# A change to a kernel

A Trainium2 kernel in Tile for eight cores. Each change is traced through the code before it is run; then its result is given, and at the end why.

## The inputs

From the reference program:

~~~python
kernel_name = 'mk_conv_preact_d1_conv_nchw512_r2_c320a2'
_drawn_inputs = setup_float32
def setup_float32(seed: int=0):
    np.random.seed(seed)
    _w = jnp.asarray
    def _rec_inputs():
        import jax
        import jax.numpy as jnp
        _gk = jax.random.key(0)
        x = -9.26e-05 + 0.9999 * jax.random.normal(jax.random.fold_in(_gk, 1), (32, 256, 48, 48), jnp.float32)
        return x
    x = _rec_inputs()
    def _L0_conv_setup():
        import jax, jax.numpy as jnp
        import numpy as np
        K = 3
        M = 4
        key = jax.random.key(0)
        ks = jax.random.split(key, 10)
        N, C, H, W = (32, 256, 48, 48)
        Cm = C // M
        P = 256
        sc = 0.05
        x = jax.random.normal(ks[0], (N, C, H, W), jnp.float32)
        Wc = jax.random.normal(ks[1], (Cm, C), jnp.float32) * sc
        bc = jax.random.normal(ks[2], (Cm,), jnp.float32) * sc
        Wkk = jax.random.normal(ks[3], (K * K,), jnp.float32) * sc
        bkk = jax.random.normal(ks[4], (K * K,), jnp.float32) * sc
        Wck = jax.random.normal(ks[5], (Cm, 2), jnp.float32) * sc
        bck = jax.random.normal(ks[6], (Cm,), jnp.float32) * sc
        b_ad = jax.random.normal(ks[7], (Cm,), jnp.float32) * sc
        Wf = jax.random.normal(ks[8], (P, Cm), jnp.float32) * sc
        bf = jax.random.normal(ks[9], (P,), jnp.float32) * sc
        return {'x': x, 'Wc': Wc, 'bc': bc, 'Wkk': Wkk, 'bkk': bkk, 'Wck': Wck, 'bck': bck, 'b_ad': b_ad, 'Wf': Wf, 'bf': bf}
    _L0_conv_all = _L0_conv_setup()
    _L0_conv_in = {k: v for k, v in _L0_conv_all.items() if k in ('Wc', 'bc', 'Wkk', 'bkk', 'Wck', 'bck', 'b_ad', 'Wf', 'bf')}
    del _L0_conv_all
    return {'x': x, 'L0_conv_Wc': _L0_conv_in['Wc'], 'L0_conv_bc': _L0_conv_in['bc'], 'L0_conv_Wkk': _L0_conv_in['Wkk'], 'L0_conv_bkk': _L0_conv_in['bkk'], 'L0_conv_Wck': _L0_conv_in['Wck'], 'L0_conv_bck': _L0_conv_in['bck'], 'L0_conv_b_ad': _L0_conv_in['b_ad'], 'L0_conv_Wf': _L0_conv_in['Wf'], 'L0_conv_bf': _L0_conv_in['bf']}
def setup_float32(seed=0):
    import zlib
    import numpy as np
    out = dict(_drawn_inputs(seed))
    spreads = {}
    factors = {'L0_conv_bc': 4.168,
     'L0_conv_Wkk': 64.0,
     'L0_conv_bkk': 8.0,
     'L0_conv_b_ad': 8.0,
     'L0_conv_bf': 4.329}
    for name, (base, spread) in spreads.items():
        noise = np.random.default_rng([zlib.crc32(name.encode()), seed]).standard_normal(out[name].shape)
        drawn = base * np.exp(spread * noise) if base else spread * noise
        out[name] = jnp.asarray(drawn.astype(out[name].dtype))
    for name, factor in factors.items():
        out[name] = (out[name] * factor).astype(out[name].dtype)
    return out
def setup_inputs():
    return {k: jnp.asarray(v).astype(jnp.bfloat16) for k, v in setup_float32(0).items()}
~~~

## The kernel

This version passes the check below.

~~~python
import ml_dtypes
import numpy as np
from concourse import mybir
from concourse.libnrt import (
    PhysicalAddress,
    get_dma_mask_from_physical,
    logical_to_physical_core_id,
)
BF = mybir.dt.bfloat16
F32 = mybir.dt.float32
ACT = mybir.ActivationFunctionType
ALU = mybir.AluOpType
AX = mybir.AxisListType
N_ARMS = 512
HW = 2304
W = 48
PR = 16
NP = 3
PN = PR * W
F_ROWS = [(0, 5), (5, 10), (10, 16), (16, 26), (26, 32), (32, 42), (42, 48)]
C_ROWS = [0, 10, 18, 26, 34, 42, 50]
NC = 6
SEGS = [[(0, 8), (8, 16), (16, 32), (32, 48)]] + 3 * [[(0, 16), (16, 32), (32, 48)]]
ENGINES_PER_SEND = 8
ORDER = (1, 4, 2, 5, 3, 6, 7)
def input_shard_spec():
    return {"x": (("core_a", "core_b", "hbm"), None, None, None)}
def _route(arm, rank):
    logical = arm.logical - arm.logical % 8 + rank
    phys = logical_to_physical_core_id(logical, arm.node_id_4, trn_type="TRN2")
    pa = PhysicalAddress.from_phys(phys, node_id=arm.node_id_4)
    mask = get_dma_mask_from_physical(arm.pa.phys, phys)
    if mask == 0xFFFF:
        mask = 0xFF00 if arm.logical % 8 == 3 else 0x00FF
    assert bin(mask).count("1") == ENGINES_PER_SEND
    return pa, mask
class Exchange:
    def __init__(self, tc, cc, land):
        self.tc, self.cc, self.land = tc, cc, land
        self.used = 0
        self.handed = {}
        self.arrived = {}
    def slot(self, p, k):
        tiles = self.land[p]
        return tiles[k % len(tiles)]
    def needs_credit(self, p, k):
        return k >= 2
    def groups(self, k, a):
        return tuple((p,) for p in ORDER) if k % 2 == 0 else ((1, 4), (2, 5), (3, 6, 7))
    def sem(self):
        self.used += 1
        return self.cc.sems[self.used - 1]
    def step(self, k, src, peers, part, credits=(), first=False):
        cc = self.cc
        view = lambda t: t[:, 2 * W * part[0] : 2 * W * part[1]]
        for group in self.groups(k, part[0]):
            key = (k % 2, part[0], group)
            if key not in self.arrived:
                self.arrived[key] = self.sem()
        arrived = {p: (group, self.arrived[k % 2, part[0], group]) for group in self.groups(k, part[0]) for p in group}
        for _, kk in credits:
            if kk not in self.handed:
                self.handed[kk] = self.sem()
        for arm in self.tc.SwitchCoreId([mybir.EngineType.Pool], n=N_ARMS):
            r = arm.logical % 8
            if r == 0:
                if first:
                    cc.wait_entry_barrier(synchronizes=[t[:] for ts in self.land.values() for t in ts])
                for q, kk in credits:
                    pa, mask = _route(arm, q)
                    cc.remote_sem_update(
                        self.handed[kk],
                        pid=pa.pnc,
                        routing_id=pa.rid,
                        dma_engine_mask=mask,
                        release=[self.slot(q, kk)[:]],
                    )
                for group in self.groups(k, part[0]):
                    cc.wait_inc(
                        arrived[group[0]][1],
                        ENGINES_PER_SEND * len(group),
                        acquire=[view(self.slot(p, k)) for p in group],
                    )
            elif r in peers:
                pa, mask = _route(arm, 0)
                if self.needs_credit(r, k) and part[0] == 0:
                    cc.wait_inc(self.handed[k], ENGINES_PER_SEND, block_collective=True)
                cc.remote_dma(
                    view(self.slot(r, k)),
                    view(src),
                    remote_sem=arrived[r][1],
                    pid=pa.pnc,
                    routing_id=pa.rid,
                    dma_engine_mask=mask,
                )
def kernel(tc, ins, outs):
    with tc.manual_schedule():
        _kernel(tc, ins, outs)
def _kernel(tc, ins, outs):
    nc = tc.nc
    x, out = ins["x"], outs[0]
    xv = x.rearrange("n (p g) h w -> n p g (h w)", g=2)
    ov = out.rearrange("n (p g) h w -> n p g (h w)", g=2)
    ident_c = nc.inline_tensor(np.eye(128, dtype=ml_dtypes.bfloat16), name="c_ident")
    group_c = nc.inline_tensor(
        np.kron(np.eye(32), np.full((4, 4), 1.0 / (8 * HW))).astype(np.float32), name="c_group"
    )
    floor_c = nc.inline_tensor(np.array([[0.0]] * 10 + [[1.0]], dtype=np.float32), name="c_floor")
    with (
        tc.sbuf_pool(name="const", bufs=1) as cp,
        tc.sbuf_pool(name="landing", bufs=1) as lp,
        tc.sbuf_pool(name="work", bufs=2) as wp,
        tc.psum_pool(name="ps_f", bufs=2) as pf,
        tc.psum_pool(name="ps_y", bufs=2) as py,
        tc.psum_pool(name="ps_o", bufs=2) as po,
        tc.psum_pool(name="ps_s", bufs=2) as ps,
    ):
        xt = [cp.tile([128, 2 * HW], BF, name=f"xt{k}") for k in range(4)]
        def seg(t, a, b):
            return t[:, 2 * W * a : 2 * W * b].rearrange("p (g n) -> p g n", g=2)
        def load(k, queue=None, **kw):
            for a, b in SEGS[k]:
                eng = queue or (nc.scalar if (k, a) == (0, 8) else nc.sync)
                mid = 40 if (k, a) == (0, 32) else b
                for lo, hi in ((a, mid), (mid, b)):
                    if lo < hi:
                        dst = seg(xt[k], a, b)[:, :, (lo - a) * W : (hi - a) * W]
                        eng.dma_start(out=dst, in_=xv[k][:, :, lo * W : hi * W], **kw)
        load(0)
        col = lambda name: ins[name].rearrange("(p o) -> p o", o=1)
        row = lambda name: ins[name].rearrange("(o f) -> o f", o=1)
        ident = cp.tile([128, 128], BF, name="ident")
        group = cp.tile([128, 128], F32, name="group")
        wc = cp.tile([64, 256], BF, name="wc")
        wf = cp.tile([128, 2, 2, 64], BF, name="wf")
        bf_col = cp.tile([128, 2], BF, name="bf_col")
        wck = cp.tile([64, 2], BF, name="wck")
        cols = cp.tile([64, 2], BF, name="cols")
        brow = cp.tile([1, 128], BF, name="brow")
        ones10 = cp.tile([1, 11], BF, name="ones10")
        floor = cp.tile([11, 1], F32, name="floor")
        sel = cp.tile([11, 9], BF, name="sel")
        wsel = cp.tile([64, 2, 11], BF, name="wsel")
        nc.gpsimd.dma_start(out=ident[:], in_=ident_c[:, :])
        warm = cp.tile([1, 1], F32, name="warm")
        nc.vector.memset(warm[:], 0.0)
        nc.scalar.activation(warm[:], warm[:], ACT.Sqrt)
        nc.scalar.dma_start(out=wc[:], in_=ins["L0_conv_Wc"][:, :])
        nc.scalar.dma_start(out=group[:], in_=group_c[:, :])
        for d in range(2):
            nc.sync.dma_start(out=wf[:, :, d, :], in_=ins["L0_conv_Wf"].rearrange("(p g) c -> p g c", g=2))
        nc.sync.dma_start(out=bf_col[:], in_=ins["L0_conv_bf"].rearrange("(p g) -> p g", g=2))
        nc.gpsimd.dma_start(out=wck[:], in_=ins["L0_conv_Wck"][:, :])
        nc.gpsimd.dma_start(out=cols[:, 1:2], in_=col("L0_conv_bck"))
        nc.gpsimd.dma_start(out=sel[0:9, :], in_=ident_c[0:9, 0:9])
        nc.gpsimd.dma_start(out=sel[9:10, :], in_=row("L0_conv_Wkk"))
        nc.gpsimd.dma_start(out=sel[10:11, :], in_=row("L0_conv_bkk"))
        nc.gpsimd.dma_start(out=brow[:, 0:64], in_=row("L0_conv_bc"))
        nc.gpsimd.dma_start(out=brow[:, 64:128], in_=row("L0_conv_bc"))
        nc.gpsimd.dma_start(out=floor[:], in_=floor_c[:, :])
        nc.gpsimd.memset(wsel[:], 0.0)
        nc.gpsimd.tensor_copy(wsel[:, 0, 0:9], wck[:, 1:2].to_broadcast([64, 9]))
        nc.gpsimd.tensor_copy(wsel[:, 0, 9:11], wck[:, 0:1].to_broadcast([64, 2]))
        pid_pool = nc.gpsimd.partition_id()
        nc.gpsimd.tensor_copy(wsel[:, 1, 10:11], cols[:, 1:2])
        nc.gpsimd.dma_start(out=cols[:, 0:1], in_=col("L0_conv_b_ad"))
        dummy = cp.tile([128, 512], BF, name="dummy")
        nc.vector.memset(dummy[:], 0.0)
        one = cp.tile([1, 1], BF, name="one")
        nc.vector.memset(one[:], 1.0)
        nc.vector.memset(ones10[:, 0:10], 1.0)
        nc.vector.memset(ones10[:, 10:11], 0.0)
        fpad = [cp.tile([128, 50, 50], BF, name=f"fpad{i}") for i in range(2)]
        wds = [cp.tile([128, 3, 128], BF, name=f"wd{i}") for i in range(2)]
        vvs = [cp.tile([128, 2, 11], BF, name=f"vv{i}") for i in range(2)]
        mvs = [cp.tile([128, 6, 2], F32, name=f"mv{i}") for i in range(2)]
        for t in fpad:
            nc.vector.memset(t[0:64, 0:50:49, :], 0.0)
            nc.vector.memset(t[64:128, 48:50, :], 0.0)
            nc.vector.memset(t[:, :, 0:50:49], 0.0)
        for t in wds:
            nc.vector.memset(t[64:128, :, 64:128], 0.0)
        for t in vvs:
            nc.vector.memset(t[:, :, 10:11], 0.0)
        for t in mvs:
            nc.vector.memset(t[:], 0.0)
        def warm_pe(n):
            pt = py.tile([128, 512], F32, name="py")
            for _ in range(n):
                nc.tensor.matmul(pt[:, 0:480], lhsT=dummy[:, 0:128], rhs=dummy[:, 0:480], start=True, stop=True)
        wct = cp.tile([128, 2, 2, 64], BF, name="wct")
        wft = cp.tile([128, 2, 128], BF, name="wft")
        fbias = cp.tile([128, 2], F32, name="fbias")
        rml = cp.tile([11, 3, 2, 64], BF, name="rml")
        rmu = cp.tile([11, 3, 64], BF, name="rmu")
        def setup_in():
            pt = po.tile([128, 2, 64], BF, name="po")
            wcv = wc[:].rearrange("o (p g) -> o g p", g=2)
            for g in range(2):
                nc.tensor.transpose(pt[:, g, :], wcv[:, g, :], ident[0:64, 0:64])
            nc.scalar.copy(wct[:], pt[:].unsqueeze(2).to_broadcast([128, 2, 2, 64]))
        def setup_dyn():
            pw = po.tile([11, 2, 64], F32, name="po")
            for j in range(2):
                nc.tensor.matmul(pw[:, j, :], lhsT=wsel[:, j, :], rhs=ident[0:64, 0:64], start=True, stop=True)
            w01 = cp.tile([11, 2, 64], F32, name="w01")
            nc.scalar.copy(w01[:], pw[:])
            tmp = cp.tile([11, 9, 64], F32, name="rtmp")
            nc.gpsimd.tensor_tensor(
                tmp[:],
                sel[:].unsqueeze(2).to_broadcast([11, 9, 64]),
                w01[:, 0:1, :].to_broadcast([11, 9, 64]),
                op=ALU.mult,
            )
            for dst, t0 in ((rml[:, :, 0, :], 0), (rml[:, :, 1, :], 6), (rmu[:], 3)):
                nc.gpsimd.tensor_tensor(
                    dst, tmp[:, t0 : t0 + 3, :], w01[:, 1:2, :].to_broadcast([11, 3, 64]), op=ALU.add
                )
        def setup_out():
            pt = py.tile([128, 2, 128], BF, name="py")
            for g in range(2):
                nc.tensor.transpose(pt[:, g, :], wf[:, g, :, :].rearrange("p d c -> p (d c)"), ident[:])
            return pt
        def setup_fbias():
            pt = po.tile([128, 2], F32, name="po")
            for g in range(2):
                nc.tensor.matmul(pt[:, g : g + 1], lhsT=wft[0:64, g, :], rhs=cols[:, 0:1], start=True, stop=True)
            nc.vector.tensor_tensor(fbias[:], pt[:], bf_col[:], op=ALU.add)
        land = {
            p: [lp.tile([128, 2 * HW], BF, name=f"land{p}_{i}") for i in range(2)]
            for p in range(1, 8)
        }
        class Image:
            def __init__(self, k):
                self.k, self.t = k, xt[k]
                self.fp, self.wd, self.vv, self.mv = fpad[k % 2], wds[k % 2], vvs[k % 2], mvs[k % 2]
                self.m1 = wp.tile([128, NP, 2, 384], BF, name="m1", bufs=1)
                self.mt = wp.tile([128, 6 * 336], BF, name="mt", bufs=1)
                self.ps = None
                self.slots = 0
                self.pf = {}
                self.py = {}
            def rows(self, a, b):
                for sa, sb in SEGS[self.k]:
                    lo, hi = max(a, sa), min(b, sb)
                    if lo < hi:
                        yield lo, hi, seg(self.t, sa, sb)[:, :, (lo - sa) * W : (hi - sa) * W]
            def sums(self, j):
                if self.ps is None:
                    self.ps = ps.tile([128, 4, 96], F32, name="small")
                views = [v[:, :, i : i + 96] for _, _, v in self.rows(j * PR, (j + 1) * PR) for i in range(0, v.shape[2], 96)]
                for i, v in enumerate(views):
                    nc.tensor.matmul(self.ps[:, 0:2], lhsT=ident[:], rhs=v, start=j + i == 0, stop=j == 2 and i == 7)
            def squares(self, eng, a, b):
                self.squares_of(eng, self.t[:, a * 768 : b * 768])
            def squares_of(self, eng, xs):
                n = int(np.prod(xs.shape[1:]))
                acc = self.mv[:, self.slots, 1:2]
                self.slots += 1
                if eng is nc.scalar:
                    junk = wp.tile([128, 2 * PN], BF, name="junk", bufs=1)
                    out = junk[:, :n] if len(xs.shape) == 2 else junk[:, :n].rearrange("p (g n) -> p g n", g=2)
                    nc.scalar.activation(out, xs, ACT.Square, accum_out=acc)
                else:
                    junk = wp.tile([128, 768], BF, name="junk_v", bufs=1)
                    eng.scalar_tensor_tensor(junk[:], xs, 1.0, xs, op0=ALU.mult, op1=ALU.mult, accum_out=acc)
            def squares_pool(self):
                n = 768
                self.sq = wp.tile([128, 3, n], BF, name="sq", bufs=1)
                for i in range(3):
                    xs = self.t[:, HW + i * n : HW + (i + 1) * n]
                    nc.gpsimd.tensor_tensor(self.sq[:, i, :], xs, xs, op=ALU.mult)
            def squares_sum(self):
                for i in range(12):
                    nc.tensor.matmul(
                        self.ps[:, 2:4], lhsT=ident[:], rhs=self.sq[:, i // 4, i % 4 * 192 : (i % 4 + 1) * 192], start=i == 0, stop=i == 11
                    )
            def halves_max(self, j):
                if (j * PR, j * PR + 8) in SEGS[self.k]:
                    u, v = seg(self.t, j * PR, j * PR + 8), seg(self.t, j * PR + 8, (j + 1) * PR)
                else:
                    both = seg(self.t, j * PR, (j + 1) * PR)
                    u, v = both[:, :, 0:384], both[:, :, 384:768]
                nc.vector.tensor_tensor(self.m1[:, j], u, v, op=ALU.max)
            def stat(self, j):
                self.sums(j)
                self.squares(nc.scalar, 2 * j, 2 * j + 2)
                self.halves_max(j)
            def sums_end(self):
                if self.k == 0:
                    nc.vector.tensor_reduce(self.mv[:, 0, 0:1], self.ps[:, 0:2], axis=AX.XY, op=ALU.add)
                else:
                    nc.vector.tensor_reduce(self.mv[:, 0:2, 0], self.ps[:, 0:2], axis=AX.X, op=ALU.add)
                if self.k:
                    nc.vector.tensor_reduce(self.mv[:, self.slots, 1:2], self.ps[:, 2:4], axis=AX.XY, op=ALU.add)
                    self.slots += 1
            def maxima(self, steps):
                m = lambda off, n: self.mt[:, off : off + 6 * n].rearrange("p (a n) -> p a n", a=6)
                lv = [self.m1[:].rearrange("p j g n -> p (j g) n"), m(0, 192), m(6 * 192, 96), m(6 * 288, 48)]
                for i in steps:
                    if i < 3:
                        n = 192 >> i
                        nc.vector.tensor_tensor(lv[i + 1], lv[i][:, :, 0:n], lv[i][:, :, n : 2 * n], op=ALU.max)
                    else:
                        nc.vector.tensor_reduce(
                            self.vv[:, :, 0:9].rearrange("p g (j b) -> p j g b", j=NP),
                            lv[3].rearrange("p (j g) (b w) -> p j g b w", g=2, w=16),
                            axis=AX.X,
                            op=ALU.max,
                        )
            def scale(self):
                pg = ps.tile([128, self.slots, 2], F32, name="small")
                nc.tensor.matmul(pg[:], lhsT=group[:], rhs=self.mv[:, 0 : self.slots, :], start=True, stop=True)
                k0 = self.k == 0
                if self.k < 3:
                    warm_pe(6 if k0 else 4)
                if k0:
                    csum = wp.tile([128, 2], F32, name="csum", bufs=1)
                    junk = wp.tile([128, 96], F32, name="junk_s", bufs=1)
                    for g in range(2):
                        nc.scalar.activation(junk[:], self.ps[:, g, :], ACT.Copy, accum_out=csum[:, g : g + 1])
                    csum = csum[:]
                else:
                    csum = self.mv[:, 0:2, 0]
                gm = wp.tile([128, 2], F32, name="gm")
                m2 = wp.tile([128, 1], F32, name="m2")
                e2 = wp.tile([128, 1], F32, name="e2")
                rstd = wp.tile([128, 1], F32, name="rstd")
                nm = wp.tile([128, 2, 9], BF, name="nm")
                nc.vector.tensor_reduce(gm[:], pg[:].rearrange("p j s -> p s j"), axis=AX.X, op=ALU.add)
                gm9 = gm[:, 0:1].to_broadcast([128, 9])
                nc.vector.tensor_scalar(e2[:], gm[:, 1:2], 1e-5, None, op0=ALU.add)
                nc.vector.scalar_tensor_tensor(m2[:], gm[:, 0:1], gm[:, 0:1], gm[:, 1:2], op0=ALU.mult, op1=ALU.min)
                nc.scalar.activation(rstd[:], m2[:], ACT.Sqrt, bias=e2[:], scale=-1.0)
                nc.vector.tensor_scalar(nm[:, 0, :], gm9, -1.0, None, op0=ALU.mult)
                nc.vector.scalar_tensor_tensor(nm[:, 1, :], gm9, -1.0, nm[:, 0, :], op0=ALU.mult, op1=ALU.subtract)
                if k0:
                    self.maxima(range(1, 2))
                else:
                    nc.vector.tensor_scalar(self.vv[:, :, 9], csum, 1.0 / HW, gm[:, 0:1], op0=ALU.mult, op1=ALU.subtract)
                nc.vector.reciprocal(rstd[:], rstd[:])
                self.ws = wp.tile([128, 2, 128], BF, name="ws")
                nc.vector.tensor_scalar(
                    self.ws[:].rearrange("p g c -> p (g c)"), wct[:].rearrange("p g d c -> p (g d c)"), rstd[:], None, op0=ALU.mult
                )
                if k0:
                    self.maxima(range(2, 3))
                    nc.vector.tensor_scalar(self.vv[:, :, 9], csum, 1.0 / HW, gm[:, 0:1], op0=ALU.mult, op1=ALU.subtract)
                    self.maxima(range(3, 4))
                self.nm = nm
            def start(self):
                pb = ps.tile([128, 1], F32, name="small")
                pgk = ps.tile([11, 128], F32, name="small")
                nc.tensor.matmul(pb[:], lhsT=brow[:], rhs=one[:], start=True, stop=False)
                nc.tensor.matmul(pgk[:], lhsT=ones10[:], rhs=brow[:], start=True, stop=False)
                for g in range(2):
                    for j in range(2):
                        nc.tensor.matmul(pb[:], lhsT=self.ws[:, g, :], rhs=self.nm[:, j, 0:1], start=False, stop=g + j == 2)
                for g in range(2):
                    for j in range(2):
                        nc.tensor.matmul(pgk[0:9, :], lhsT=self.nm[:, j, :], rhs=self.ws[:, g, :], start=False, stop=False)
                self.f_mm(0)
                for g in range(2):
                    nc.tensor.matmul(pgk[:], lhsT=self.vv[:, g, :], rhs=self.ws[:, g, :], start=False, stop=g == 1)
                self.f_mm(1)
                self.fb = wp.tile([128, 1], F32, name="fb")
                nc.scalar.copy(self.fb[:], pb[:])
                self.gk = wp.tile([11, 128], BF, name="gk")
                if self.k == 0:
                    nc.scalar.activation(self.gk[:], pgk[:], ACT.Relu, bias=floor[:])
                else:
                    nc.vector.tensor_scalar(self.gk[:], pgk[:], floor[:], None, op0=ALU.max)
                self.f_act(0)
                self.f_act(1, vector=True)
            def dyn(self):
                pl = ps.tile([128, 3, 128], F32, name="small")
                pu = po.tile([128, 3, 64], F32, name="po")
                nc.tensor.matmul(pl[:].rearrange("p a b -> p (a b)"), lhsT=self.gk[:], rhs=rml[:].rearrange("p a b c -> p (a b c)"), start=True, stop=True)
                nc.tensor.matmul(pu[:].rearrange("p a b -> p (a b)"), lhsT=self.gk[:], rhs=rmu[:].rearrange("p a b -> p (a b)"), start=True, stop=True)
                nc.scalar.activation(self.wd[0:64, :, :], pl[0:64], ACT.Relu)
                nc.vector.tensor_scalar(self.wd[64:128, :, 0:64], pu[64:128], 0.0, None, op0=ALU.max)
            def f_mm(self, c):
                a, b = F_ROWS[c]
                pt = pf.tile([128, 480], F32, name="pf")
                for lo, hi, v in self.rows(a, b):
                    for g in range(2):
                        nc.tensor.matmul(
                            pt[:, (lo - a) * W : (hi - a) * W], lhsT=self.ws[:, g, :], rhs=v[:, g, :], start=g == 0, stop=g == 1
                        )
                self.pf[c] = pt
            def f_act(self, c, vector=False):
                a, b = F_ROWS[c]
                v = self.pf[c][:, : (b - a) * W].rearrange("p (r w) -> p r w", w=W)
                for h, up in ((slice(0, 64), 1), (slice(64, 128), 0)):
                    dst = self.fp[h, a + up : b + up, 1:49]
                    if vector:
                        nc.vector.tensor_scalar(dst, v[h], self.fb[h, :], 0.0, op0=ALU.add, op1=ALU.max)
                    else:
                        nc.scalar.activation(dst, v[h], ACT.Relu, bias=self.fb[h, :])
            def conv(self, c, fill=2):
                a, b = C_ROWS[c], C_ROWS[c + 1]
                pt = py.tile([128, 512], F32, name="py")
                for _ in range(fill):
                    nc.tensor.matmul(pt[:, 0:480], lhsT=dummy[:, 0:128], rhs=dummy[:, 0:480], start=True, stop=True)
                for s in range(3):
                    nc.tensor.matmul(pt[:, : (b - a) * W], lhsT=self.wd[:, s, :], rhs=self.fp[:, a:b, s : s + W], start=s == 0, stop=s == 2)
                self.py[c] = pt
            def y_act(self, c):
                a, b = C_ROWS[c], C_ROWS[c + 1]
                if c == 0:
                    self.yc = wp.tile([128, HW], BF, name="yc", bufs=1)
                lo, hi = max(a, 2), min(b, 48)
                pt = self.py[c]
                if self.k + c == 0:
                    hi -= 2
                nc.scalar.copy(self.yc[0:64, a * W : hi * W], pt[0:64, 0 : (hi - a) * W])
                nc.scalar.copy(self.yc[64:128, (lo - 2) * W : (b - 2) * W], pt[64:128, (lo - a) * W : (b - a) * W])
                if self.k + c == 0:
                    nc.scalar.copy(self.yc[0:64, hi * W : b * W], pt[0:64, (hi - a) * W : (b - a) * W])
            def finish(self, c):
                cs = slice(c * 384, (c + 1) * 384)
                ((_, _, xv8),) = self.rows(8 * c, 8 * c + 8)
                for g in range(2):
                    pt = po.tile([128, 384], F32, name="po")
                    nc.tensor.matmul(pt[:], lhsT=wft[:, g, :], rhs=self.yc[:, cs], start=True, stop=True)
                    xs = xv8[:, g, :]
                    nc.vector.scalar_tensor_tensor(xs, pt[:], fbias[:, g : g + 1], xs, op0=ALU.add, op1=ALU.add)
        with tc.collective(
            replica_groups=[list(range(8))],
            shared_outs=[t[:] for ts in land.values() for t in ts],
            sems=4 * 7 + 3 * 3 + 2,
        ) as cc:
            ex = Exchange(tc, cc, land)
            def store(n, src, part, pool=False):
                a, b = part
                eng, me = (nc.gpsimd, pid_pool) if pool else (nc.sync, pid)
                eng.dma_start(out=ov[n][:, :, a * W : b * W], in_=seg(src, a, b), cond=me == 0)
            P = ORDER
            def sent(k, part):
                store(k, im.t, part)
                credits = [(p, k) for p in ORDER if ex.needs_credit(p, k)] if part[0] == 0 else []
                ex.step(k, im.t, P, part, credits=credits, first=k + part[0] == 0)
                for p in P:
                    store(4 * p + k, ex.slot(p, k), part, pool=part[1] - part[0] == 8 and p in (4, 3))
            im = Image(0)
            warm_pe(6)
            im.sums(0)
            im.squares(nc.scalar, 0, 1)
            im.squares(nc.scalar, 1, 2)
            im.halves_max(0)
            im.sums(1)
            im.squares(nc.scalar, 2, 3)
            im.halves_max(1)
            nc.vector.memset(xt[1][0:1, 0:1], 0.0)
            load(1)
            pid = nc.sync.partition_id()
            im.squares(nc.vector, 3, 4)
            im.sums(2)
            for a in (32, 40):
                for _, _, v in im.rows(a, a + 8):
                    im.squares_of(nc.scalar, v)
            im.halves_max(2)
            setup_dyn()
            setup_in()
            pt = setup_out()
            im.sums_end()
            im.maxima(range(1))
            for k in (2, 3):
                load(k, cond=pid == 0)
            im.scale()
            nc.scalar.copy(wft[:], pt[:])
            nxt = Image(1)
            nxt.squares(nc.scalar, 0, 1)
            nxt.squares_pool()
            im.start()
            im.dyn()
            nxt.squares(nc.scalar, 1, 2)
            nxt.halves_max(0)
            nxt.halves_max(1)
            setup_fbias()
            im.conv(0, fill=1)
            im.f_mm(2)
            for k in range(4):
                if k:
                    nxt = Image(k + 1) if k < 3 else None
                last = nxt is None
                if k and not last:
                    nxt.squares_pool()
                for c in range(NC):
                    im.y_act(c)
                    if c == 0:
                        im.f_act(2, vector=k == 0)
                        im.f_mm(3)
                        im.finish(0)
                        im.f_act(3)
                        im.conv(1, fill=2 if k else 0)
                        im.f_mm(4)
                        if k == 0:
                            nxt.halves_max(2)
                            nxt.squares(nc.scalar, 2, 3)
                    elif c == 1:
                        im.conv(2, fill=2 if k else 0)
                        if k:
                            im.f_mm(5)
                        im.finish(1)
                        if k == 0:
                            im.f_mm(5)
                            nxt.sums(0)
                        im.f_act(4)
                    elif c == 2:
                        im.f_act(5)
                        im.finish(2)
                        im.conv(3, fill=2 if k else 0)
                        im.f_mm(6)
                        if k == 0:
                            nxt.sums(1)
                    elif c == 3:
                        im.conv(4)
                        im.f_act(6)
                        if k == 2:
                            nxt.scale()
                        im.finish(3)
                        if k == 1:
                            nxt.squares(nc.scalar, 1, 3)
                            nxt.halves_max(2)
                            nxt.maxima(range(2))
                        if k < 2:
                            nxt.sums(2)
                            nxt.squares_sum()
                            nxt.maxima(range(2, 4))
                            nxt.sums_end()
                    elif c == 4:
                        im.conv(5)
                        if k == 2:
                            nxt.start()
                        im.finish(4)
                        if k < 2:
                            nxt.scale()
                    else:
                        if not last:
                            nxt.start() if k < 2 else nxt.dyn()
                        im.finish(5)
                        if not last:
                            if k < 2:
                                nxt.dyn()
                            nxt.conv(0, fill=1)
                            nxt.f_mm(2)
                    if k == 0 and c == 1:
                        nxt.maxima(range(2))
                    elif k == 1 and c in (1, 2):
                        nxt.sums(c - 1)
                        nxt.halves_max(c - 1)
                        if c == 2:
                            nxt.squares(nc.scalar, 0, 1)
                    elif k == 2 and c == 0:
                        nxt.stat(0)
                    elif k == 2 and c == 1:
                        nxt.sums(1)
                        nxt.squares(nc.scalar, 2, 3)
                        nxt.halves_max(1)
                        nxt.sums(2)
                        nxt.halves_max(2)
                        nxt.squares_sum()
                        nxt.maxima(range(2))
                        nxt.sums_end()
                        nxt.maxima(range(2, 4))
                    for part in SEGS[k]:
                        if part[1] == 8 * (c + 1):
                            sent(k, part)
                            if k == 0 and c in (3, 5):
                                load(1 + c // 2, queue=nc.gpsimd, cond=pid_pool != 0)
                im = nxt
~~~

## The check

Each version is built for the chip and then run in the instruction-level simulator with its race detector on. The run must end, and the outputs must be finite and agree with the reference within bounds. A version can fail by a data race, a semaphore race, a deadlock, NaN or inf, wrong values, a read of memory that it has not written, or a refusal by the build. The simulator fills memory that was never written with NaN and refuses most reads of bytes that still belong to an earlier tile. Tile gives a tile its slot at its first write; tiles of one tag take their slots in the order in which the code first writes them, while other ready work may be reordered; a deadlock over slots is found when the kernel is built. The race detector takes semaphore waits and drains, with what follows from them, as order. Queue order serves between TensorE's matmuls and transposes, except in the row-tile case below; on another engine it does not order a compute instruction's write after an earlier compute instruction's read, whatever the distance. It also counts as data races, when nothing orders them, two engines on one PSUM bank and 32-partition quadrant, reads included; two matmuls from different row tiles of one tiling mode into one bank and quadrant; and two Pool instructions in which different Q7 cores both read or both write the same 16 partitions, the cores being counted from each operand's start partition. A wait on an engine's compute instruction covers its earlier compute instructions. Most reads of SBUF or PSUM bytes last written under another tensor's name are refused, padding included.

## Change 1, to the kernel above

~~~diff
--- before.py
+++ after.py
@@ -17,7 +17,7 @@
 PR = 16
 NP = 3
 PN = PR * W
-F_ROWS = [(0, 5), (5, 10), (10, 16), (16, 26), (26, 32), (32, 42), (42, 48)]
+F_ROWS = [(0, 5), (5, 9), (9, 16), (16, 26), (26, 32), (32, 42), (42, 48)]
 C_ROWS = [0, 10, 18, 26, 34, 42, 50]
 NC = 6
 SEGS = [[(0, 8), (8, 16), (16, 32), (32, 48)]] + 3 * [[(0, 16), (16, 32), (32, 48)]]
~~~

### Trace

1. The single hunk changes `F_ROWS`: chunk 1 goes from rows 5–10 to rows 5–9, and chunk 2 from rows 10–16 to rows 9–16. It touches the column counts of `f_mm(1)` and `f_mm(2)` in the "pf" PSUM tag, and the rows of `fpad` that `f_act(1)` and `f_act(2)` write. Pools, tags, semaphores and the exchange are untouched, and `C_ROWS` is unchanged.

2. Do the new chunks fit their PSUM tile? `pt = pf.tile([128, 480], F32, name="pf")` is 1920 bytes. Chunk 1 uses 4·48 = 192 columns and chunk 2 uses 7·48 = 336. Both stay inside 480 columns and one 2 KiB bank, so this closes by arithmetic.

3. Does `rows` split the new ranges correctly? For image 0, `SEGS[0]` begins (0,8),(8,16),(16,32).
   - Chunk 1 (5,9) yields (5,8) and (8,9), at output columns 0–144 and 144–192.
   - Chunk 2 (9,16) yields only (9,16), at columns 0–336; its x view starts at row 1 of segment (8,16).
   - For images 1–3, with first segment (0,16), each chunk is a single piece.
   - Each piece runs g=0 with `start=True`, then g=1. The g=0 `start` of piece (8,9) clears the bank's written-bits after piece (5,8) has finished both g steps, so nothing remains to be accumulated there. The Trainium skill's PSUM page says that only bits are cleared, not data.

4. Which `fpad` rows are written, and when? `dst = self.fp[h, a + up : b + up, 1:49]`, with up=1 on partitions 0–63 and up=0 on 64–127.
   - `f_act(0)`, rows (0,5): upper 1..5, lower 0..4.
   - `f_act(1)`, rows (5,9): upper 6..9, lower 5..8.
   - `f_act(2)`, rows (9,16): upper 10..16, lower 9..15.

   Over all chunks the rows still tile 0..48 with no gap, so the finished array is complete. What remains is when row 9 arrives.

5. What does `conv(0)` read? `C_ROWS` gives a=0, b=10, and `rhs=self.fp[:, a:b, s : s + W]` covers padded rows 0..9 on all 128 partitions. The upper half needs 0..9: row 0 from the memset, rows 1..9 from chunks 0 and 1. The lower half needs 0..9, but chunks 0 and 1 supply only 0..8. Under the old table chunk 1 reached lower row 9.

6. Does `f_act(2)` come before `conv(0)`? For image 0 the order is `im.start()` (`f_act(0)`, `f_act(1, vector=True)`), `im.dyn()`, `setup_fbias()`, `im.conv(0, fill=1)`, `im.f_mm(2)`. Then the loop runs `im.y_act(c)`, and only at c == 0 `im.f_act(2, vector=k == 0)`. So `f_act(2)` follows `conv(0)` in the code. Tile takes its dependencies from that order, so the late write becomes a write after a read, not a producer that the matmul waits for.

7. Does any memset cover lower row 9? `t[0:64, 0:50:49, :]` covers upper rows 0 and 49; `t[64:128, 48:50, :]` covers lower rows 48 and 49; `t[:, :, 0:50:49]` covers columns 0 and 49 in every row. On lower row 9, columns 1..48 are untouched. `fpad` comes from the bufs=1 "const" pool under its own names, and no other printed line writes those bytes. At image 0's `conv(0)` they were therefore never written and hold the NaN fill.

8. Could zero weights hide them? `nc.vector.memset(t[64:128, :, 64:128], 0.0)` zeroes only output columns 64–127 of the lower weights. `self.wd[64:128, :, 0:64]` holds the dynamic taps. A zero weight times NaN is still NaN in any case. All three shifts `s` read columns within 1..48 of that row, so the last 48 columns of `pt` become NaN; `y_act(0)` copies them to `yc` and `finish(0)` would carry them into the output.

9. Later images: image 1 uses `fpad[1]` and meets the same hole, since `nxt.conv(0, fill=1)` precedes its `f_act(2)`. Image 2 reuses `fpad[0]`, where lower row 9 holds image 0's value: finite but stale. Image 3 likewise reads image 1's.

10. Other convolutions: `conv(1)` reads padded rows 10..17. Upper needs f rows 9..16 and lower 10..17, supplied by chunks 2 and 3, and `f_act(2)` and `f_act(3)` both precede `im.conv(1, ...)`. From `conv(2)` on, the chunk bounds are unchanged. No further fault there.

11. Weighing: the read in image 0's first real convolution happens on every schedule, before any stale-value error of image 2 could appear, and no race accompanies it. The forecast is failure by a read of never-written memory, `fpad0[64:128, 9, 1:49]` in `conv(0)`; the same event could be reported as NaN, which is the nearest alternative.

Verdict before the run: it reads memory that it has not written, or goes out of bounds (chance of passing: 2 in 100).

### Result

The version read memory that it had not written, or went out of bounds.

~~~text
concourse.bass_interp.WorkerFailure: Worker process crashed during simulation: 1 (exit code 1), 2 (exit code 1), 3 (exit code 1), 4 (exit code 1), 5 (exit code 1), 6 (exit code 1), 7 (exit code 1), 8 (exit code 1)
Worker 1 raised RuntimeError: Attempt to read data for sbuf tensor fpad0_168 (id: 25) accessed memory that's partially uninitialized
(The other workers' errors are in this exception's `raised`, and on stderr.)
~~~

## Trying a fix

Steps 5 to 9 found this: worker 1's `fpad0_168` (id: 25), partly uninitialized, is `fpad0`, whose lower row 9 `conv(0)` reads before `f_act(2)`. All eight workers exited with code 1. Running chunk 2 before `conv(0)` supplies the row, for images 1 to 3 too.

~~~diff
--- before.py
+++ after.py
@@ -479,6 +479,7 @@
             nxt.halves_max(1)
             setup_fbias()
+            im.f_mm(2)
+            im.f_act(2, vector=True)
             im.conv(0, fill=1)
-            im.f_mm(2)
             for k in range(4):
                 if k:
@@ -490,5 +491,4 @@
                     im.y_act(c)
                     if c == 0:
-                        im.f_act(2, vector=k == 0)
                         im.f_mm(3)
                         im.finish(0)
@@ -544,6 +544,7 @@
                             if k < 2:
                                 nxt.dyn()
+                            nxt.f_mm(2)
+                            nxt.f_act(2)
                             nxt.conv(0, fill=1)
-                            nxt.f_mm(2)
                     if k == 0 and c == 1:
                         nxt.maxima(range(2))
~~~

Chunks 0 to 2 then fill upper rows 1 to 16 and lower rows 0 to 15 before each `conv(0)` reads rows 0 to 9. The two "pf" slots still suffice: `f_act(0)` or `f_act(1)` frees the one that `f_mm(2)` takes, and `f_act(2)` still precedes `f_mm(4)`. No tile or semaphore is added, and `finish(0)` still follows. The reordering across engines leaves a small risk of a changed wait or race. Chance of passing: 93 in 100.

The patched version passed the check.

The run confirms that chunk 2 written before `conv(0)` closes the hole; the patched version was not run on a chip. The patch cures the fault and keeps the new `F_ROWS`. It gives up an overlap: `conv(0)` now waits for both halves of chunk 2, though within that chunk it needs only lower row 9. The moves for image 0 and for images 1 to 3 were tested together, so neither is proven alone.

## Why change 1 failed

The rule comes from the code and the check: for most reads, this matmul's included, a byte that is read needs an earlier write in code order, and Tile draws no wait on a write that stands later. Before the change, chunk (5, 10) wrote lower row 9 in `f_act(1)`, ahead of `conv(0)`.

A chip would be harmed too: by the code, image 0 would convolve whatever SBUF held there, and image 2, reusing `fpad[0]`, would take image 0's row 9 (not run).

The trace in hindsight. Steps 5 to 7 decided it. The recount agrees: 192 and 336 columns, lower rows 5..8 and 9..15.

Step 10 holds: for the lower half chunk 2 writes rows 9..15 and chunk 3 writes 16..25, which together cover rows 10..17. Step 8 is loose where it says that all three shifts read columns within 1..48: s = 0 reads columns 0..47 and s = 2 reads 2..49, and columns 0 and 49 are memset. Each of the 48 outputs still takes in an unwritten column, so its conclusion stands.

The result settles the choice left open in step 11: the checker refused the read itself, before any NaN was reported. The stale rows of images 2 and 3 in step 9 were never reached in the failing run. The patched version does not have them, since `f_act(2)` stands before `conv(0)` for every image.

To carry over. When row chunks of a producer are re-cut, check for each partition half, with its own row shift, that the chunks and memsets written before each consumer in code order still cover every row that consumer reads, not just that all chunks together cover the array.
